# Two chained attention layers with residual adds and a range-checked fallback

A Trainium2 kernel in Tile, and a series of changes to it. Each change is traced through the code, then its result is given.

The kernel runs two attention layers per image. With 16 halves of 256 rows, `NI` is (8, 16), `PER_LAYER` is 128 and `PER_IMAGE` is 256 steps. TensorE multiplies, ScalarE takes the exponentials without a maximum and writes high float32r parts, and VectorE forms the low parts and adds up the second layer's denominators; DMAs move rows, and `general_path` runs if a range check fails. Side work is filed with `put` under a step and a slot "a" or "b", and additions can be deferred in `later_sums`. Large temporaries get their place from `wide`, which picks the permitted key with the smallest planned end in `free_at`; the framework then makes a new tile wait until the slot's earlier tile has had its last read. From step 8 on `tc.manual_schedule()` is in force.

## The inputs

The reference program's inputs, by name, type and shape:

~~~text
x: float32 [4, 64, 64, 256]
L0_conv_Wq: float32 [256, 32]
L0_conv_bq: float32 [32]
L0_conv_Wk: float32 [256, 32]
L0_conv_bk: float32 [32]
L0_conv_Wv: float32 [256, 256]
L0_conv_bv: float32 [256]
L0_conv_gamma: float32 []
L1_conv_Wf: float32 [256, 32]
L1_conv_bf: float32 [32]
L1_conv_Wg: float32 [256, 32]
L1_conv_bg: float32 [32]
L1_conv_Wh: float32 [256, 128]
L1_conv_bh: float32 [128]
L1_conv_Wo: float32 [128, 256]
L1_conv_bo: float32 [256]
~~~

## The kernel

This version passes the check below. Parts that the changes do not touch are left out, as marked.

~~~python
from contextlib import ExitStack
import concourse.bass as bass
import concourse.tile as tile
from concourse import mybir
from concourse.masks import make_identity
from concourse._compat import with_exitstack
F32 = mybir.dt.float32
F32R = mybir.dt.float32r
I32 = mybir.dt.int32
AF = mybir.ActivationFunctionType
ALU = mybir.AluOpType
AX = mybir.AxisListType
P = 128
QB = 512
QB0 = 256
NT = QB // P
S = 32
DOWN = 2.0**-13
EPS = 2.0**-12
UP = 2.0**12
AHEAD = 3
OUT_AT = "5a 6b 11a 12b 13b 14b"
FIRST_OUT_AT = "2a 3a 5a 5b 5b 6b"
MOVED_AT = 1
KEEP, AHEAD_OF = 3, 1.0
Q_AHEAD = 6
VALUES_FROM = {7: 7 * 16 + 5, 6: 6 * 16 + 9}
VALUES_AT = [(0, ())] + [(2 * j - 2, (3, 7)) for j in range(1, 6)] + [(10, (1, 5, 9)), (13, (1, 5, 9))]
WIDE = 8
MANUAL_FROM = 8
SEEN_FROM, SEEN_EVERY = 17, 6
SPLIT1 = (0, 2, 4, 6, 8, 10, 12, 14)
MOVED_LAST = (2, 3, 4, 5, 6, 7, 8)
WHOLE_LAST = (12, 14)
MOVED_SUMS = (3, 5, 7, 9, 11, 14)
SUM_MIN, SUM_MAX, VALUE_MAX, GAMMA_MAX = 2.0**-64, 2.0**96, 2.0**16, 2.0**14
def general_path(tc, x, w0, w1, wo, bo, gamma, out):
    nc = tc.nc
    B, N, C = x.shape
    NCC, NB, NI = C // P, N // QB, N // (2 * P)
    D = w0[0].shape[1]
    CV = (w0[4].shape[1], w1[4].shape[1])
    with ExitStack() as ctx:
        const = ctx.enter_context(tc.tile_pool(name="g_const", bufs=1))
        data = ctx.enter_context(tc.tile_pool(name="g_data", bufs=1))
        work = ctx.enter_context(tc.tile_pool(name="g_work", bufs=2))
        ps_st = ctx.enter_context(tc.tile_pool(name="g_ps_st", bufs=2, space=bass.MemoryType.PSUM))
        ps_acc = ctx.enter_context(tc.tile_pool(name="g_ps_acc", bufs=1, space=bass.MemoryType.PSUM))
        ps_side = ctx.enter_context(tc.tile_pool(name="g_ps_side", bufs=2, space=bass.MemoryType.PSUM))
        ident = const.tile([P, P], F32, name="g_ident")
        make_identity(nc, ident)
        ones = const.tile([P, P], F32, name="g_ones")
        nc.vector.memset(ones, 1.0)
        sel = const.tile([P, P], F32, name="g_sel")
        nc.vector.memset(sel, 0.0)
# ... lines 56 to 58 left out
        for l, (q_w, q_b, k_w, k_b, v_w, v_b) in enumerate((w0, w1)):
# ... lines 60 to 62 left out
            ):
                w_sb = const.tile([P, NCC, P], F32, name=f"g_w{what}{l}")
                nc.vector.memset(w_sb, 0.0)
                b_sb = const.tile([P, 1], F32, name=f"g_b{what}{l}")
# ... lines 67 to 73 left out
            v_sb = const.tile([P, NCC, CV[l]], F32, name=f"g_wv{l}")
            nc.sync.dma_start(v_sb, v_w.rearrange("(c p) d -> p c d", p=P))
            wv.append(v_sb)
            vb_sb = const.tile([P, CV[l]], F32, name=f"g_bv{l}")
            nc.sync.dma_start(vb_sb, v_b.partition_broadcast(P))
            bv.append(vb_sb)
        wo_sb = const.tile([P, C], F32, name="g_wo")
        nc.sync.dma_start(wo_sb, wo)
        bo_sb = const.tile([P, C], F32, name="g_bo")
        nc.sync.dma_start(bo_sb, bo.partition_broadcast(P))
        gamma_sb = const.tile([P, 1], F32, name="g_gamma")
        nc.sync.dma_start(gamma_sb, gamma.partition_broadcast(P))
        def side_psum(name):
            return ps_side.tile([P, QB], F32, tag="g_side", name=name)
        with tc.For_i(0, B, 1, name="g_images") as b:
            xT = []
            for j in range(NB):
                x_nat = work.tile([P, NT, C], F32, tag="g_x_nat", name=f"g_x_nat_{j}")
                src = x[bass.ds(b, 1), j * QB : (j + 1) * QB, :].rearrange("b (t p) c -> p (b t) c", p=P)
                nc.sync.dma_start(x_nat, src)
                xT.append(data.tile([P, NCC, QB], F32, tag="g_xT", bufs=NB, name=f"g_xT_{j}"))
# ... lines 95 to 99 left out
            for l in range(2):
                q_t, k_t, v_t = [], [], []
                for j in range(NB):
                    for dst, w_sb, b_sb, what in ((q_t, wq[l], bq[l], "q"), (k_t, wk[l], bk[l], "k")):
                        dst.append(data.tile([P, QB], F32, tag=f"g_{what}", bufs=NB, name=f"g_{what}_{l}_{j}"))
# ... lines 105 to 108 left out
                    v_t.append(data.tile([P, NT, CV[l]], F32, tag=f"g_v{l}", bufs=NB, name=f"g_v_{l}_{j}"))
# ... lines 110 to 117 left out
                for j in range(NB):
                    m8 = work.tile([P, NT, NB], F32, tag="g_m8", name=f"g_m8_{l}_{j}")
                    diag = work.tile([P, NT, P], F32, tag="g_diag", name=f"g_diag_{l}_{j}")
                    for t in range(NT):
# ... lines 122 to 128 left out
                        m = work.tile([P, 1], F32, tag="g_m", name=f"g_m_{l}_{j}_{t}")
# ... lines 130 to 134 left out
                    acc = ps_acc.tile([P, NCC, QB], F32, tag="g_acc", name=f"g_acc_{l}_{j}")
                    p_sum = work.tile([P, 2, QB], F32, tag="g_p_sum", name=f"g_p_sum_{l}_{j}")
                    for i in range(NI):
                        st = ps_st.tile([P, 2, QB], F32, tag="g_st", name=f"g_st_{l}_{j}_{i}")
# ... lines 139 to 145 left out
                        p = work.tile([P, 2, QB], F32, tag="g_p", name=f"g_p_{l}_{j}_{i}")
# ... lines 147 to 164 left out
                    r = work.tile([P, QB], F32, tag="g_r", name=f"g_r_{l}_{j}")
                    nc.vector.reciprocal(r, ps)
                    o_sb = work.tile([P, NCC, QB], F32, tag="g_o", name=f"g_o_{l}_{j}")
# ... lines 168 to 173 left out
                    y = work.tile([P, NT, C], F32, tag="g_y", name=f"g_y_{j}")
# ... lines 175 to 186 left out
def fast_path(ctx: ExitStack, tc: tile.TileContext, x, w0, w1, wo, bo, gamma, out, off):
    nc = tc.nc
    B, N, C = x.shape
    NCC = C // P
    NB = N // QB
    D = w0[0].shape[1]
    CV = (w0[4].shape[1], w1[4].shape[1])
    W = C + 2
    ROW = C + 4
    assert C == 2 * P and CV == (C, P) and D == 32 and N % QB == 0
    G = (4, 2)
    NQ = (N // QB0, N // QB)
    NI = (N // (G[0] * P), N // (G[1] * P))
    NS = QB0 // P
    NH = N // QB0
    split = [[l == 0 or i in SPLIT1 for i in range(NI[l])] for l in range(2)]
    V1 = NI[1] - sum(split[1])
    PER_LAYER = NQ[0] * NI[0]
    PER_IMAGE = 2 * PER_LAYER
    assert NQ[1] * NI[1] == PER_LAYER
    const = ctx.enter_context(tc.tile_pool(name="const", bufs=1))
    data = ctx.enter_context(tc.tile_pool(name="data", bufs=1))
    work = ctx.enter_context(tc.tile_pool(name="work", bufs=2))
    dram = ctx.enter_context(tc.tile_pool(name="dram", bufs=1, space=bass.MemoryType.DRAM))
    ps_main = ctx.enter_context(tc.tile_pool(name="ps_main", bufs=1, space=bass.MemoryType.PSUM))
    ps_side = ctx.enter_context(tc.tile_pool(name="ps_side", bufs=2, space=bass.MemoryType.PSUM))
    turned = {}
    def load_squares(key, tokens):
        t = work.tile([P, NCC, QB0], F32, tag="squares", bufs=2, name="squares_" + "_".join(map(str, key)))
        for c in range(NCC):
            for a in range(P // S):
                ch = c * P + a * S
                nc.sync.dma_start(
                    t[a * S : (a + 1) * S, c, :].rearrange("j (b i) -> j b i", i=S),
                    tokens[:, ch : ch + S].rearrange("(b j) i -> j b i", j=S),
                )
        turned[key] = t
    def load_half(b, h):
        if b < B and h < NH:
            load_squares((b, 0, h), x[b, h * QB0 : (h + 1) * QB0, :])
    rows = {}
    LEAD_BUFS = sum(split[1])
    LEAD = V1 // NS
    def load_first(h):
        if h < NH:
            tiles = []
            for n in range(h * NS, (h + 1) * NS):
                tiles.append(data.tile([P, C], F32, tag="v1", bufs=V1, name=f"x_nat_{n}"))
                nc.sync.dma_start(tiles[-1], x[0, n * P : (n + 1) * P, :])
            rows[0, 0, h] = (tiles, ident)
    ident = work.tile([P, NT, QB0], F32, tag="moved", bufs=1, name="ident")[:, 0, :P]
    for h in range(LEAD):
        load_first(h)
    make_identity(nc, ident)
    ident_dram = dram.tile([P, P], F32, name="ident_dram")
    nc.sync.dma_start(ident_dram, ident)
    ones = const.tile([P, 1], F32, name="ones")
    nc.vector.memset(ones, 1.0)
    quarters = const.tile([P, NT], F32, name="quarters")
    nc.vector.memset(quarters, 0.0)
    for t in range(NT):
        nc.vector.memset(quarters[t * S : (t + 1) * S, t : t + 1], 1.0)
    inverse = const.tile([P, 2, N // P], F32, name="inverse")
    seen_v = const.tile([P, 2, NH], F32, name="seen_v")
    down = const.tile([P, 1], F32, name="down")
    nc.vector.memset(down, -DOWN)
    nc.vector.memset(seen_v, 0.0)
    wqk, bqk, wv = [], [], []
    bv1 = const.tile([P, 1], F32, name="bv1")
    gamma_sb = const.tile([P, 1], F32, name="gamma")
    wo_sb = const.tile([P, C], F32, name="wo")
    for l, (q_w, q_b, k_w, k_b, v_w, v_b) in enumerate((w0, w1)):
        queue = (nc.scalar, nc.gpsimd)[l]
        w_sb = work.tile([P, NCC, 2 * D], F32, tag="small", bufs=4, name=f"wqk_whole{l}")
        b_sb = const.tile([P, 1], F32, name=f"bqk{l}")
# ... lines 262 to 264 left out
        w_parts = const.tile([P, NCC, 4 * D], F32R, name=f"wqk{l}")
        high, low = w_parts[:, :, : 2 * D], w_parts[:, :, 2 * D :]
        nc.scalar.copy(high, w_sb)
        nc.vector.tensor_sub(low, w_sb, high.bitcast(F32))
        wqk.append(w_parts)
        bqk.append(b_sb)
        v_sb = const.tile([P, NCC, CV[l]], F32, name=f"wv{l}")
        queue.dma_start(v_sb, v_w.rearrange("(c p) d -> p c d", p=P))
        wv.append(v_sb)
    nc.gpsimd.dma_start(bv1, w1[5].rearrange("(c o) -> c o", o=1))
    nc.gpsimd.dma_start(wo_sb, wo)
    nc.gpsimd.dma_start(gamma_sb, gamma.partition_broadcast(P))
    def side_psum(name):
        return ps_side.tile([P, QB], F32, tag="side", name=name)
    v0 = []
    for j in range(NB):
        forms = {}
        for what, col in (("h", 1.0), ("l", 0.0), ("d", -EPS)):
            t = const.tile([P, NT, ROW], F32R, tag=f"v0{what}_{j}", name=f"v0{what}_{j}")
# ... lines 284 to 287 left out
    bias = dram.tile([2, C], F32, name="bias")
    def bias_unit():
        rows = work.tile([P, C], F32, tag="small", bufs=4, name="bias_v")
# ... lines 291 to 293 left out
        wide_bias = work.tile([P, P], F32, tag="small", bufs=4, name="wide_bias")
# ... lines 295 to 298 left out
        rows = work.tile([P, C], F32, tag="small", bufs=4, name="bias_o")
# ... lines 300 to 306 left out
    now = [-1]
    def put(n, slot, *stages):
        todo.setdefault((n, slot), []).extend(stages)
    def lead_psum(key, name, tag):
        if key < (0, 0, 2 * AHEAD):
            return ps_main.tile([P, QB], F32, tag=tag, name=name)
        return side_psum(name)
    def transpose_stages(b, l, h):
        key = (b, l, h)
        lead = b == l == 0 and h % 2 == 1
        def turn():
            tag = "v1_parts" if lead else "xT"
            xT[key] = data.tile([P, NCC, QB0], F32, tag=tag, bufs=LEAD_BUFS if lead else 1, name=f"xT_{b}_{l}_{h}")
# ... lines 320 to 330 left out
        def cut():
            x_parts[key] = [
                (data if lead else work).tile(
                    [P, NCC, QB0],
                    F32R,
                    tag="v1_parts" if lead else "squares",
                    bufs=LEAD_BUFS if lead else 2,
                    name=f"x{what}_{b}_{l}_{h}",
                )
                for what in "hl"
            ]
            nc.scalar.copy(x_parts[key][0], xT[key])
        def rest():
            nc.vector.tensor_sub(x_parts[key][1], xT[key], x_parts[key][0].bitcast(F32))
            if b == l == 0:
                load_first(h + LEAD)
        return turn, cut, rest
    def qk_stages(b, l, h):
# ... lines 349 to 354 left out
        def multiply():
            t["ps"] = side_psum(f"psqk_{b}_{l}_{h}")[:, :QB0]
            for c in range(NCC):
                for n in range(2):
                    nc.tensor.matmul(
                        t["ps"],
                        wqk[l][:, c, :],
                        x_parts[key][n][:, c, :],
                        start=(c == n == 0),
                        stop=(c == NCC - 1 and n == 1),
                    )
        def take():
            t["parts"] = data.tile(
                [P, QB0],
                F32R,
                tag="v1_parts" if lead else "qk_parts",
                bufs=LEAD_BUFS if lead else 1,
                name=f"qk_parts_{b}_{l}_{h}",
            )
            nc.scalar.copy(t["parts"][bottom, :].bitcast(F32), t["ps"][top, :])
        def add():
            whole = t["parts"][bottom, :].bitcast(F32)
            nc.vector.scalar_tensor_tensor(whole, t["ps"][bottom, :], bqk[l][bottom, :], whole, ALU.add, ALU.add)
        def cut():
            nc.scalar.copy(t["parts"][top, :], t["parts"][bottom, :].bitcast(F32))
        def rest():
            parts = t["parts"]
            nc.vector.tensor_sub(parts[bottom, :], parts[bottom, :].bitcast(F32), parts[top, :].bitcast(F32))
            if part == 0:
                qk_dram[b, l, j] = dram.tile([2, 2, D, QB], F32, name=f"qk_dram_{b}_{l}_{j}")
# ... lines 385 to 387 left out
            if b == l == 0:
                near = parts.rearrange("(h w d) n -> h w d n", h=2, w=2)
                load_k(b, l, j, cols, near)
                if h == 0:
                    load_q(b, l, j, cols, near)
        return multiply, take, add, cut, rest
    def v_stages(b, l, h):
        key = (b, l, h)
# ... lines 396 to 398 left out
        def multiply():
            t["ps"] = ps = lead_psum(key, f"psv_{b}_{l}_{h}", "pair")[:, : NS * CV[l]].rearrange("p (t c) -> p t c", c=CV[l])
            for n in range(NS):
                for c in range(NCC):
                    nc.tensor.matmul(
                        ps[:, n, :],
                        xT[key][:, c, n * P : (n + 1) * P],
                        wv[l][:, c, :],
                        start=(c == 0),
                        stop=(c == NCC - 1),
                    )
        def look(high, seen):
            ps = side_psum(f"look_{b}_{h}").rearrange("p (t c) -> p t c", c=C)
            nc.scalar.activation(ps, high.bitcast(F32), AF.Abs, accum_out=seen)
        def take():
            ps = t["ps"]
            seen = seen_v[:, l, h : h + 1]
            if cut_v:
                if l == 0:
                    tiles = slice(part * NS, (part + 1) * NS)
                    t["forms"] = [v0[j][what][:, tiles, :C] for what in ("h", "l", "d")]
                else:
                    v = data.tile([P, 3 * NS, P], F32R, tag="v1_parts", bufs=sum(split[1]), name=f"v_{b}_{h}")
                    t["forms"] = [v[:, n * NS : (n + 1) * NS, :] for n in range(3)]
                    v_t[b, h] = dict(zip("hld", t["forms"]))
                if b == B - 1 and h in WHOLE_LAST and l == 1:
                    v_whole[h] = (
                        const.tile([P, G[1], P], F32, tag=kept_whole, name=f"v_whole_{h}")
                        if h == NH - 2
                        else work.tile([P, G[1], P], F32, tag="whole", bufs=1, name=f"v_whole_{h}")
                    )
                    nc.scalar.copy(v_whole[h], ps)
                nc.scalar.activation(t["forms"][0], ps, AF.Copy, scale=1.0 - DOWN)
                if b == l == 0:
                    put(SEEN_FROM + SEEN_EVERY * h, "b", lambda: look(t["forms"][0], seen))
                else:
                    nc.scalar.activation(t["forms"][1], ps, AF.Abs, accum_out=seen)
            else:
                v_t[b, h] = data.tile([P, G[1], P], F32, tag="v1", bufs=V1, name=f"v_{b}_{h}")
                nc.scalar.copy(v_t[b, h], ps)
                nc.scalar.activation(ps, ps, AF.Abs, accum_out=seen)
        def rest():
            if cut_v:
                high, low, d = t["forms"]
                nc.vector.scalar_tensor_tensor(d, high.bitcast(F32), -1.0 - EPS, t["ps"], ALU.mult, ALU.add)
                nc.vector.scalar_tensor_tensor(low, d.bitcast(F32), UP, high.bitcast(F32), ALU.mult, ALU.add)
        return multiply, take, rest
    def project_stages(b, l, h):
        return transpose_stages(b, l, h), qk_stages(b, l, h), v_stages(b, l, h)
    def load_rows(dst, parts, which, order):
        for n, h in enumerate(order):
            nc.gpsimd.dma_start(dst[n * D : (n + 1) * D, :], parts[h, which])
    def load_q(b, l, j, cols=slice(0, QB), parts=None):
        if (b, l, j) not in q_t:
            q_t[b, l, j] = data.tile([P, QB], F32R, tag="q", bufs=2, name=f"q_{b}_{l}_{j}")
        parts = qk_dram[b, l, j].bitcast(F32R) if parts is None else parts
        load_rows(q_t[b, l, j][:, cols], parts, 0, (0, 0, 1, 1))
    def load_k(b, l, j, cols=slice(0, QB), parts=None):
        if (b, l, j) not in k_t:
            k_t[b, l, j] = data.tile([P, QB], F32R, tag="k", bufs=NB, name=f"k_{b}_{l}_{j}")
        parts = qk_dram[b, l, j].bitcast(F32R) if parts is None else parts
        load_rows(k_t[b, l, j][:, cols], parts, 1, (0, 1, 0, 1))
    def nothing():
        pass
    moved_until, in_slot = [0.0, 0.0], {}
    last_block = B * PER_IMAGE - NI[1]
    free_at = {n: -1.0 for n in range(WIDE)}
    free_at.update({(j, what): -1.0 for j in (NB - 2, NB - 1) for what in "hld"})
# ... lines 467 to 469 left out
    def wide(name, until, dtype=F32):
        step = now[0] % PER_IMAGE - PER_LAYER
        until_step = until - (now[0] - now[0] % PER_IMAGE) - PER_LAYER
        def may_have(k):
            if isinstance(k, int):
                return True
            if isinstance(k, str):
                return step >= 0 and now[0] // PER_IMAGE == B - 1
            if dtype != F32R or step < 0:
                return False
            return now[0] // PER_IMAGE == B - 1 or until_step < VALUES_FROM[k[0]]
        which = min((k for k in free_at if may_have(k)), key=free_at.get)
        free_at[which] = until
        while any(held is not None and held == in_slot.get(which) for _, _, _, held in later_sums):
            later_sums.pop(0)[2]()
        in_slot[which] = name
        if isinstance(which, str):
            return const.tile([P, NT, QB0], dtype, tag=which, name=name)
        if not isinstance(which, int):
            return v0[which[0]][which[1]][:, :, :C]
        return work.tile([P, NT, QB0], dtype, tag=f"wide{which}", bufs=1, name=name)
    def small(name):
        return work.tile([P, C], F32, tag="small", bufs=4, name=name)
    class Step:
        def __init__(self, b, l, j, i):
            self.n = b * PER_IMAGE + l * PER_LAYER + j * NI[l] + i
            self.b, self.l, self.j, self.i = b, l, j, i
            self.first, self.last = i == 0, i == NI[l] - 1
            self.split = split[l][i]
            self.of_last = self.n >= last_block
            if self.of_last and i in WHOLE_LAST:
                self.split = False
            self.late = self.of_last
            self.moved = MOVED_LAST if self.of_last else MOVED_SUMS
            self.key = f"{b}_{l}_{j}_{i}"
        def scores(self):
            b, l, j, i = self.b, self.l, self.j, self.i
            n = 2 * QB // G[l]
            q0 = j * n % QB
            index = j * NI[1] + i
            in_pair = index > 0 and index % 2 == 0 if l == 1 else b > 0 and j == i == 0
            tag = "pair" if in_pair else "st"
            st = ps_main.tile([P, G[l], n], F32, tag=tag, name=f"st_{self.key}")
            for g in range(G[l]):
                kt = G[l] * i + g
                nc.tensor.matmul(
                    st[:, g, :],
                    k_t[b, l, kt // NT][:, kt % NT * P : (kt % NT + 1) * P],
                    q_t[b, l, j * n // QB][:, q0 : q0 + n],
                    start=True,
                    stop=True,
                )
            s_flat = st.rearrange("p g n -> p (g n)").rearrange("p (a n) -> p a n", n=QB0)
            if self.split:
                self.high = wide(f"high_{self.key}", self.n + 0.6, F32R)
                nc.scalar.activation(self.high, s_flat, AF.Exp, bias=down)
            kept = self.n - 0.3 if l == 0 else self.n + 1.8
            if l == 1 and i in self.moved:
                a = self.moved.index(i) % 2 if self.late else 0
                moved_until[a] = max(moved_until[a], self.n - 0.4) + 2.3
                kept = max(kept, moved_until[a])
            self.p = wide(f"p_{self.key}", kept)
            nc.scalar.activation(self.p, s_flat, AF.Exp)
        def move_sum(self):
            b, j, i = self.b, self.j, self.i
            if self.l == 1 and i in self.moved:
                order, both = self.moved.index(i), 1 + self.late
                if order < both:
                    tag = accumulators[2 * (j % 2) + order] if self.late else "moved"
                    pool = const if self.late else work
                    moved_sums[b, j, order] = pool.tile(
# ... lines 541 to 547 left out
        def cut_low(self):
            if self.split:
                self.low = wide(f"low_{self.key}", self.n + 0.7, F32R)
                nc.vector.tensor_sub(self.low, self.p, self.high.bitcast(F32))
        def cut_both(self):
            if self.split:
                self.d = wide(f"d_{self.key}", self.n + (1.0 if self.l == 0 else 1.9), F32R)
                nc.vector.scalar_tensor_tensor(
                    self.d, self.low.bitcast(F32), -UP, self.high.bitcast(F32), ALU.mult, ALU.add
                )
        def add_up(self, p_sum):
            if self.l == 0 or self.i in self.moved:
                return
            kept = [i for i in range(NI[1]) if i not in self.moved]
            if self.i == kept[0]:
                first_p.append(self.p)
                return
            def issue():
                other = first_p.pop(0) if self.i == kept[1] else p_sum
                nc.vector.tensor_add(p_sum, other, self.p)
            later_sums.append((1.15, self.n + (KEEP if self.n < last_block else 0), issue, f"p_{self.key}"))
        def products_first(self, acc, s, what):
# ... lines 570 to 573 left out
            for g in range(G[0]):
# ... lines 575 to 580 left out
                )
        def products_second(self, acc, parts, halves=(slice(0, QB // QB0),), between=None):
            v = v_t[self.b, self.i]
            if self.of_last and self.i in v_whole:
# ... lines 585 to 604 left out
    def out_rows(b, j, s):
        row = j * QB0 + s * P
        return out[b, row : row + P, :]
    def take_first(b, j, acc, o, s):
        o.append(work.tile([P, W], F32, tag="o", name=f"o_{b}_{j}_{s}"))
        nc.scalar.activation(o[s], acc[2 * s][:, :W], AF.Copy, scale=1.0 + EPS)
    def end_first(b, j, acc, o, n_next):
# ... lines 612 to 616 left out
        def residual(s):
            def issue():
                n = j * NS + s
                g = work.tile([P, 1], F32, tag="g", name=f"g_{key}_{s}")
                nc.vector.reciprocal(inverse[:, 0, n : n + 1], o[s][:, C : C + 1])
                nc.vector.tensor_mul(g, inverse[:, 0, n : n + 1], gamma_sb)
                x_new = small(f"x1_{key}_{s}")
                if j == NQ[0] - 1:
                    if s == 0:
                        rows[b, 1, NH - 1] = ([], idents.pop(b))
                    rows[b, 1, NH - 1][0].append(x_new)
                nc.vector.scalar_tensor_tensor(x_new, o[s][:, :C], g, x_old[s], ALU.mult, ALU.add)
                if part == 0 and s == 0:
                    x1_dram[b, jj] = dram.tile([QB, C], F32, name=f"x1_dram_{b}_{jj}")
                row = part * QB0 + s * P
                if j < NQ[0] - 1:
                    nc.sync.dma_start(x1_dram[b, jj][row : row + P, :], x_new)
                nc.gpsimd.dma_start(out_rows(b, j, s), x_new, accum_op=ALU.add)
            return issue
        if j < NQ[0] - 1:
            put(n_next + 1, "b", residual(0))
            put(n_next + 2, "b", residual(1))
        else:
            put(n_next, "a", residual(0))
            put(n_next, "b", residual(1))
    def take_first_two(b, j, acc):
        o = []
        for h in range(QB // QB0):
            o.append(work.tile([P, W], F32, tag="o", name=f"o_{b}_{j}_{h}"))
            nc.scalar.activation(o[h][:, :QB0], acc[0][:, h * QB0 : (h + 1) * QB0], AF.Copy, scale=1.0 + EPS)
        return o
    def end_second(b, j, acc, p_sum, o, n_next):
        key = f"{b}_{j}"
        sums = [None]
        def add_moved():
            nc.vector.tensor_add(p_sum, p_sum, moved_sums[b, j, 0])
        def fold():
            sums[0] = data.tile([P, QB], F32, tag="xT", bufs=1, name=f"sums_{key}")
            nc.vector.tensor_add(sums[0].rearrange("p (a n) -> p a n", n=QB0), p_sum[:, :NS, :], p_sum[:, NS:, :])
        wait = j < NQ[1] - 1
        if not wait:
            while later_sums:
                later_sums.pop(0)[2]()
        for h in range(QB // QB0):
            nc.vector.tensor_add(o[h][:, :QB0], o[h][:, :QB0], acc[1][:, h * QB0 : (h + 1) * QB0])
        held = {}
        def store():
            held["dram"] = dram.tile([P, QB], F32, name=f"sums_dram_{key}")
            nc.sync.dma_start(held["dram"], sums[0])
        def gather():
            held["rows"] = data.tile([P, NT, P], F32, tag="xT", bufs=1, name=f"rows_{key}")
            for t in range(NT):
                part = held["dram"][:, t * P : (t + 1) * P].rearrange("(g r) q -> r g q", r=S)
                nc.sync.dma_start(held["rows"][t * S : (t + 1) * S, :, :], part)
        def add_rows():
            rows = held["rows"]
            nc.vector.tensor_add(rows[:, : NT // 2, :], rows[:, : NT // 2, :], rows[:, NT // 2 :, :])
            nc.vector.tensor_add(rows[:, 0, :], rows[:, 0, :], rows[:, 1, :])
        n = j * NT
        def count():
            held["ps"] = ps = side_psum(f"ps_sums_{key}")
            nc.tensor.matmul(ps[:, :NT], held["rows"][:, 0, :], quarters, start=True, stop=True)
        def divide():
            nc.vector.reciprocal(inverse[:, 1, n : n + NT], held["ps"][:, :NT])
        def output(h):
            def multiply():
                held[h] = ps = side_psum(f"pso_{key}_{h}").rearrange("p (s c) -> p s c", c=C)
                for s in range(NS):
                    nc.tensor.matmul(ps[:, s, :], o[h][:, s * P : (s + 1) * P], wo_sb, start=True, stop=True)
            def give():
                for s in range(NS):
                    t = h * NS + s
                    y = small(f"y_{key}_{t}")
                    nc.scalar.activation(y, held[h][:, s, :], AF.Copy, scale=inverse[:, 1, n + t : n + t + 1])
                    row = j * QB + t * P
                    nc.gpsimd.dma_start(out[b, row : row + P, :], y, accum_op=ALU.add)
            return multiply, give
        out_at = OUT_AT if wait else FIRST_OUT_AT
        if wait:
            put(n_next + MOVED_AT, "b", lambda: later_sums.append((1.15, n_next + 3, add_moved, None)))
            put(n_next + MOVED_AT, "b", lambda: later_sums.append((0.6, n_next + 4, fold, f"p_sum_{b}_{j}")))
        else:
            put(n_next, "b", add_moved)
            put(n_next + 1, "b", fold)
        out_at = out_at.split()
        put_all(n_next, " ".join(out_at[:3]), (store, gather, add_rows))
        count_at, *outputs_at = [int(at[:-1]) for at in out_at[-3:]]
        put(n_next + count_at, "b", count)
        put(n_next + count_at + 1, "a", divide)
        for h, at in enumerate(outputs_at):
            multiply, give = output(h)
            put(n_next + at, "b", multiply)
            put(n_next + at + 1, "b", give)
    ending = {}
    def load_last_rows():
        ending["x"] = []
        for h in range(QB // QB0):
            t = work.tile([P, NS, C], F32, tag="squares", bufs=2, name=f"x_last_{h}")
            row = N - QB + h * QB0
            nc.sync.dma_start(t, out[B - 1, row : row + QB0, :].rearrange("(s p) c -> p s c", p=P))
            ending["x"] += [t[:, n, :] for n in range(NS)]
    def last_sums(p_sum):
        for p in (steps[-2].p, moved_sums[B - 1, NQ[1] - 1, 0], steps[-1].p):
            nc.vector.tensor_add(p_sum, p_sum, p)
        ending["sums"] = sums = data.tile([P, QB], F32, tag="xT", bufs=1, name="sums_last")
        nc.vector.tensor_add(sums.rearrange("p (a n) -> p a n", n=QB0), p_sum[:, :NS, :], p_sum[:, NS:, :])
    def last_denominators():
        ps = side_psum("ps_last")
        for t in range(NT):
            nc.tensor.matmul(
                ps[:, t : t + 1], ending["sums"][:, t * P : (t + 1) * P], ones[:, :1], start=True, stop=True
            )
        nc.vector.reciprocal(inverse[:, 1, -NT:], ps[:, :NT])
        in_range(inverse[:, 1, -NT:])
        nc.vector.tensor_scalar(low, size, 1.0, None, ALU.is_lt)
    def count_off():
        count = side_psum("count")[:1, :1]
        nc.tensor.matmul(count, ones, low, start=True, stop=True)
        nc.scalar.copy(off, count)
    def last_outputs(acc, o):
        halves = range(QB // QB0)
        ps = [ps_main.tile([P, 2, QB], F32, tag=("st", "pair")[h], name=f"pso_last_{h}") for h in halves]
# ... lines 739 to 750 left out
    def run(stages):
        for u in stages:
            u()
# ... lines 754 to 760 left out
    where = {(s.b, s.l, s.j, s.i): n for n, s in enumerate(steps)}
    def put_all(n, at, stages):
        for where, stage in zip(at.split(), stages):
            put(n + int(where[:-1]), where[-1], stage)
    def put_half(n, b, h, at):
        (turn, cut, rest), qk, v = project_stages(b, 1, h)
        load = nothing if h == NH - 1 else lambda: load_squares((b, 1, h), x1_rows(b, h))
        put_all(n, at, (load, turn, cut, rest, qk[0], qk[1], qk[2], qk[3], qk[4], v[0], v[1], v[2]))
    def put_next(n, b, h, at):
        (turn, cut, rest), qk, v = project_stages(b, 0, h)
        def keep():
            turn()
            xT_dram[b, h] = dram.tile([P, NCC, QB0], F32, name=f"xT_dram_{b}_{h}")
            nc.sync.dma_start(xT_dram[b, h], xT[b, 0, h])
        load = lambda: load_half(b, h)
        put_all(n, at, (load, keep, cut, rest, qk[0], qk[1], qk[2], qk[3], qk[4]))
    def put_values(m, b, h):
        v = v_stages(b, 0, h)
        def fetch():
            xT[b, 0, h] = work.tile([P, NCC, QB0], F32, tag="squares", bufs=2, name=f"xT_again_{b}_{h}")
            nc.sync.dma_start(xT[b, 0, h], xT_dram[b, h])
        put(m - 3, "a", fetch)
        put(m, "b", v[0])
        put(m + 1, "a", v[1])
        put(m + 1, "b", v[2])
    idents = {}
    def load_ident(b):
        idents[b] = work.tile([P, P], F32, tag="ident", bufs=1, name=f"ident_{b}")
        nc.sync.dma_start(idents[b], ident_dram)
    def plan(n, b, l, j):
# ... lines 791 to 796 left out
        if l == 1:
            if j == 0:
                put_half(n, b, NH - 1, "2b 3a 3b 4a 5b 6a 6b 6b 7a 7b 8a 8b")
            if b + 1 < B:
                if j == 0:
                    put_next(n, b + 1, NH - 1, "9b 11a 11b 12a 13b 14a 14b 14b 15b")
                else:
                    first, at = VALUES_AT[j]
                    for k, m in enumerate(at):
                        put_values(n + m, b + 1, first + k)
    def x1_rows(b, h):
        jj, part = divmod(h, QB // QB0)
        return x1_dram[b, jj][part * QB0 : (part + 1) * QB0, :]
    steps[0].scores()
    steps[1].scores()
# ... lines 812 to 814 left out
    keys = [(b, l, j) for b in range(B) for l in range(2) for j in range(NB)][NB:]
    acc, p_sum, o = None, None, []
    tensor_clock, vector_clock = 0.0, 0.0
    put(1, "b", bias_unit)
    size = const.tile([P, 1], F32, name="size")
    low = const.tile([P, 1], F32, name="low")
    def in_range(sums_inverse):
        n = sums_inverse.shape[-1]
        good = small("good")[:, :n]
        nc.vector.tensor_scalar(good, sums_inverse, 1.0 / SUM_MAX, None, ALU.is_ge)
        nc.vector.scalar_tensor_tensor(good, sums_inverse, 1.0 / SUM_MIN, good, ALU.is_le, ALU.mult)
        nc.vector.tensor_reduce(low, good, AX.X, ALU.min)
        nc.vector.tensor_mul(size, size, low)
    def sizes():
        nc.vector.tensor_mul(size, gamma_sb, gamma_sb)
        nc.vector.tensor_scalar(size, size, GAMMA_MAX**2, None, ALU.is_le)
    def seen_values(l):
        good = small("good")[:, :NH]
        nc.vector.tensor_scalar(good, seen_v[:, l, :], VALUE_MAX, None, ALU.is_le)
        nc.vector.tensor_reduce(low, good, AX.X, ALU.min)
        nc.vector.tensor_mul(size, size, low)
    put(PER_LAYER - 14, "b", sizes)
    for b in range(B):
        put(b * PER_IMAGE + PER_LAYER - 12, "b", lambda: seen_values(0))
        put(b * PER_IMAGE + PER_LAYER + 5, "b", lambda: in_range(inverse[:, 0, :]))
        put(b * PER_IMAGE + PER_LAYER + NI[1] + 6, "b", lambda: seen_values(1))
        if b < B - 1:
            put((b + 1) * PER_IMAGE + NI[0] + 2, "b", lambda: in_range(inverse[:, 1, :]))
    put(last_block + 13, "b", lambda: in_range(inverse[:, 1, :-NT]))
    put(last_block + 10, "b", load_last_rows)
    for n, s in enumerate(steps):
        if s.first:
            plan(n, s.b, s.l, s.j)
    ordered = ExitStack()
    for n, s in enumerate(steps):
        now[0] = n
        b, l, j = s.b, s.l, s.j
        if n == last_block:
            tc.mark_branch_hint_location("in_range", "LikelyTaken", mybir.ALL_ENGINES)
        if n == MANUAL_FROM:
            ordered.enter_context(tc.manual_schedule())
        if s.first:
            o = []
            acc = [ps_main.tile([P, QB], F32, tag=f"acc{a}", name=f"acc{a}_{b}_{l}_{j}") for a in range(2)]
            if l == 0:
                pair = ps_main.tile([P, 2, QB], F32, tag="pair", name=f"acc_pair_{b}_{j}")
                acc += [pair[:, a, :] for a in range(2)]
            if l == 1:
                p_sum = wide(f"p_sum_{b}_{j}", n + NI[1] + MOVED_AT + 2.5)
        if l == 0 and s.i == NI[0] - 3:
            x_res[b, j] = []
            for t in range(NS):
                x_res[b, j].append(small(f"x_res_{b}_{j}_{t}"))
                row = (j * NS + t) * P
                nc.sync.dma_start(x_res[b, j][t], x[b, row : row + P, :])
                nc.sync.dma_start(out_rows(b, j, t), bias[1, :].partition_broadcast(P))
        if l == 0 and s.i == NI[0] - 2:
            for t in range(NS):
                nc.gpsimd.dma_start(x_res[b, j][t], bias[0, :].partition_broadcast(P), accum_op=ALU.add)
        ahead = steps[n + Q_AHEAD] if n + Q_AHEAD < len(steps) else None
        if ahead is not None and ahead.first:
            k = (ahead.b, ahead.l, ahead.j * (QB0, QB)[ahead.l] // QB)
            if k not in q_t:
# ... lines 878 to 948 left out
def tile_two_attention_layers(tc: tile.TileContext, *args):
    nc = tc.nc
    with tc.tile_pool(name="flag", bufs=1) as pool:
        off = pool.tile([1, 1], I32, name="off")
        fast_path(tc, *args, off)
        flag = nc.values_load(off[0:1, 0:1], min_val=0, max_val=4 * P, skip_runtime_bounds_check_because="a count")
        with tc.If(flag < 1, preferred_fallthrough_block=False, label="in_range") as usual:
            pass
        with usual.Else():
            general_path(tc, *args)
_INS = [
# ... lines 960 to 963 left out
def kernel(**inputs):
# ... lines 965 to 969 left out
    for name in _INS:
# ... lines 971 to 974 left out
        a[name] = nc.dram_tensor(f"in_{name}", v.shape, mybir.dt.from_np(v.dtype), kind="ExternalInput").ap()
    shape = inputs["x"].shape
    out = nc.dram_tensor("out", shape, F32, kind="ExternalOutput").ap()
# ... lines 978 to 993 left out
~~~

## The check

Each version is built for the chip and then run in the instruction-level simulator with its race detector on. The run must end, and the outputs must be finite and agree with the reference within bounds. A version can fail by a data race (a PSUM bank conflict among them), a semaphore race, a deadlock, NaN or inf, wrong values, a read of memory that it has not written, or a refusal by the build. The simulator fills memory that was never written with NaN and refuses most reads of bytes that still belong to an earlier tile. Tile gives a tile its slot at its first write; tiles of one tag take their slots in the order in which the code first writes them, while other ready work may be reordered; a deadlock over slots is found when the kernel is built.

## Change 1, to the kernel above

~~~diff
--- before.py
+++ after.py
@@ -21,6 +21,7 @@
 AHEAD = 3
 OUT_AT = "5a 6b 11a 12b 13b 14b"
 FIRST_OUT_AT = "2a 3a 5a 5b 5b 6b"
+LATE_OUT_AT = "9b 10b 12b"
 MOVED_AT = 1
 KEEP, AHEAD_OF = 3, 1.0
 Q_AHEAD = 6
@@ -29,9 +30,10 @@
 WIDE = 8
 MANUAL_FROM = 8
 SEEN_FROM, SEEN_EVERY = 17, 6
-SPLIT1 = (0, 2, 4, 6, 8, 10, 12, 14)
+SPLIT1 = (0, 2, 4, 5, 7, 9, 10, 12, 14)
 MOVED_LAST = (2, 3, 4, 5, 6, 7, 8)
 WHOLE_LAST = (12, 14)
+MOVED_IMAGE = (2, 3, 5, 6, 8, 9, 11, 12)
 MOVED_SUMS = (3, 5, 7, 9, 11, 14)
 SUM_MIN, SUM_MAX, VALUE_MAX, GAMMA_MAX = 2.0**-64, 2.0**96, 2.0**16, 2.0**14
 def general_path(tc, x, w0, w1, wo, bo, gamma, out):
@@ -425,7 +427,7 @@
                     v_whole[h] = (
                         const.tile([P, G[1], P], F32, tag=kept_whole, name=f"v_whole_{h}")
                         if h == NH - 2
-                        else work.tile([P, G[1], P], F32, tag="whole", bufs=1, name=f"v_whole_{h}")
+                        else work.tile([P, G[1], P], F32, tag="moved", bufs=1, name=f"v_whole_{h}")
                     )
                     nc.scalar.copy(v_whole[h], ps)
                 nc.scalar.activation(t["forms"][0], ps, AF.Copy, scale=1.0 - DOWN)
@@ -499,8 +501,8 @@
             self.of_last = self.n >= last_block
             if self.of_last and i in WHOLE_LAST:
                 self.split = False
-            self.late = self.of_last
-            self.moved = MOVED_LAST if self.of_last else MOVED_SUMS
+            self.late = b == B - 1 and l == 1
+            self.moved = MOVED_LAST if self.of_last else MOVED_IMAGE if self.late else MOVED_SUMS
             self.key = f"{b}_{l}_{j}_{i}"
         def scores(self):
             b, l, j, i = self.b, self.l, self.j, self.i
@@ -675,7 +677,13 @@
         n = j * NT
         def count():
             held["ps"] = ps = side_psum(f"ps_sums_{key}")
-            nc.tensor.matmul(ps[:, :NT], held["rows"][:, 0, :], quarters, start=True, stop=True)
+            if "rows" in held:
+                nc.tensor.matmul(ps[:, :NT], held["rows"][:, 0, :], quarters, start=True, stop=True)
+                return
+            for t in range(NT):
+                nc.tensor.matmul(
+                    ps[:, t : t + 1], sums[0][:, t * P : (t + 1) * P], ones[:, :1], start=True, stop=True
+                )
         def divide():
             nc.vector.reciprocal(inverse[:, 1, n : n + NT], held["ps"][:, :NT])
         def output(h):
@@ -691,7 +699,7 @@
                     row = j * QB + t * P
                     nc.gpsimd.dma_start(out[b, row : row + P, :], y, accum_op=ALU.add)
             return multiply, give
-        out_at = OUT_AT if wait else FIRST_OUT_AT
+        out_at = OUT_AT if wait and b < B - 1 else LATE_OUT_AT if wait else FIRST_OUT_AT
         if wait:
             put(n_next + MOVED_AT, "b", lambda: later_sums.append((1.15, n_next + 3, add_moved, None)))
             put(n_next + MOVED_AT, "b", lambda: later_sums.append((0.6, n_next + 4, fold, f"p_sum_{b}_{j}")))
@@ -699,7 +707,7 @@
             put(n_next, "b", add_moved)
             put(n_next + 1, "b", fold)
         out_at = out_at.split()
-        put_all(n_next, " ".join(out_at[:3]), (store, gather, add_rows))
+        put_all(n_next, " ".join(out_at[:-3]), (store, gather, add_rows))
         count_at, *outputs_at = [int(at[:-1]) for at in out_at[-3:]]
         put(n_next + count_at, "b", count)
         put(n_next + count_at + 1, "a", divide)
@@ -833,14 +841,14 @@
         nc.vector.tensor_scalar(good, seen_v[:, l, :], VALUE_MAX, None, ALU.is_le)
         nc.vector.tensor_reduce(low, good, AX.X, ALU.min)
         nc.vector.tensor_mul(size, size, low)
-    put(PER_LAYER - 14, "b", sizes)
+    put(PER_LAYER - NI[0], "b", sizes)
     for b in range(B):
         put(b * PER_IMAGE + PER_LAYER - 12, "b", lambda: seen_values(0))
         put(b * PER_IMAGE + PER_LAYER + 5, "b", lambda: in_range(inverse[:, 0, :]))
         put(b * PER_IMAGE + PER_LAYER + NI[1] + 6, "b", lambda: seen_values(1))
         if b < B - 1:
             put((b + 1) * PER_IMAGE + NI[0] + 2, "b", lambda: in_range(inverse[:, 1, :]))
-    put(last_block + 13, "b", lambda: in_range(inverse[:, 1, :-NT]))
+    put(last_block + 12, "b", lambda: in_range(inverse[:, 1, :-NT]))
     put(last_block + 10, "b", load_last_rows)
     for n, s in enumerate(steps):
         if s.first:
~~~

The change rewrites `SPLIT1` with nine steps, moves `v_whole_12` to tag `moved`, applies `MOVED_IMAGE`, const accumulators and an on-chip `count` to blocks 0 to 6 of the last image's second layer, and shifts `sizes` and the final `in_range`. Two things are to be checked: whether `size` is written by `sizes` before `seen_values(0)` first multiplies it, and whether the seven `v1` slots serve `load_first` with `LEAD` three.

`put(PER_LAYER - NI[0], "b", sizes)` files `sizes` under step 128 - 8 = 120. `seen_values(0)` of image 0 stays under `PER_LAYER - 12`, step 116. Only `sizes` fills `size` from other data, `gamma_sb`; `seen_values` and `in_range` both end in `nc.vector.tensor_mul(size, size, low)`. Both steps lie past `MANUAL_FROM`, and VectorE's queue is strict FIFO by the Trainium skill (PSUM — Partial Sum Buffer). The multiplication at 116 therefore reads `size` four steps before anything has written it.

Nine split steps leave `V1` = 16 - 9 = 7 slots, and `LEAD` = 7 // 2 = 3 halves put six `x_nat` tiles into them. `rest` of half h loads half h + 3 only after `turn` of half h, so four tiles stay and two arrive. Six of seven slots are in use, and this place holds.

The read of `size` is what breaks. On a chip, step 120 would overwrite the product, so only image 0's first value check would be lost; the simulator refuses the read itself.

Verdict: it reads memory that it has not written, or goes out of bounds.

Result: the version read memory that it had not written, or went out of bounds.

~~~text
RuntimeError: Attempt to read data for sbuf tensor size_468 (id: 99) accessed memory that's uninitialized
~~~

## Change 2, to the kernel above

~~~diff
--- before.py
+++ after.py
@@ -30,8 +30,8 @@
 MANUAL_FROM = 8
 SEEN_FROM, SEEN_EVERY = 17, 6
 SPLIT1 = (0, 2, 4, 6, 8, 10, 12, 14)
-MOVED_LAST = (2, 3, 4, 5, 6, 7, 8)
-WHOLE_LAST = (12, 14)
+MOVED_LAST = (2, 3, 4, 5, 6, 7)
+WHOLE_LAST = (10, 12, 14)
 MOVED_SUMS = (3, 5, 7, 9, 11, 14)
 SUM_MIN, SUM_MAX, VALUE_MAX, GAMMA_MAX = 2.0**-64, 2.0**96, 2.0**16, 2.0**14
 def general_path(tc, x, w0, w1, wo, bo, gamma, out):
@@ -425,7 +425,7 @@
                     v_whole[h] = (
                         const.tile([P, G[1], P], F32, tag=kept_whole, name=f"v_whole_{h}")
                         if h == NH - 2
-                        else work.tile([P, G[1], P], F32, tag="whole", bufs=1, name=f"v_whole_{h}")
+                        else work.tile([P, G[1], P], F32, tag="whole", bufs=2, name=f"v_whole_{h}")
                     )
                     nc.scalar.copy(v_whole[h], ps)
                 nc.scalar.activation(t["forms"][0], ps, AF.Copy, scale=1.0 - DOWN)
~~~

The change shortens `MOVED_LAST` by step 8, adds step 10 to `WHOLE_LAST`, and gives tag `whole` two buffers. Two things are to be checked: whether `v_whole_10` and `v_whole_12` each keep their own slot until the last block's products have read them, and whether step 8's `p` stays in its wide slot until `add_up`'s deferred addition has put it into `p_sum`.

`take` makes `v_whole[h]` for the last image's second layer where h is in `WHOLE_LAST`, and 10, 12 and 14 are all in `SPLIT1`. Half 14 equals `NH - 2` and goes to `const`. Halves 10 and 12 are the only tiles of tag `whole`, each first written once, and `bufs=2` gives one slot to each. Neither can displace the other before `products_second` reads it in step 10 or 12.

Step 8 is no longer in `self.moved`, so `add_up` runs on with `kept` = 0, 1, 8 to 15. Step 1's addition writes `p_sum` first, and `later_sums.pop(0)` keeps that order. Step 8's entry carries `f"p_{self.key}"`, the name `wide` stored in `in_slot`; before `wide` hands that slot on, its `while` issues the addition.

Slots are not short either. At step 8's `d`, the tiles planned past step 8 are `p_sum`, the `p` of steps 6 to 9, `high` and `low`: seven. The last image's second layer has eight slots and thirteen `const` tags plus six `v0` places for F32R, and step 10 asks for no `high`, `low` or `d`.

Verdict: it passes the check.

Result: the version passed the check.

## Change 3, to the kernel above

~~~diff
--- before.py
+++ after.py
@@ -29,9 +29,10 @@
 WIDE = 8
 MANUAL_FROM = 8
 SEEN_FROM, SEEN_EVERY = 17, 6
-SPLIT1 = (0, 2, 4, 6, 8, 10, 12, 14)
+SPLIT1 = (0, 2, 3, 5, 7, 9, 11, 12, 14)
 MOVED_LAST = (2, 3, 4, 5, 6, 7, 8)
 WHOLE_LAST = (12, 14)
+MOVED_IMAGE = (2, 3, 5, 6, 8, 9, 11, 12)
 MOVED_SUMS = (3, 5, 7, 9, 11, 14)
 SUM_MIN, SUM_MAX, VALUE_MAX, GAMMA_MAX = 2.0**-64, 2.0**96, 2.0**16, 2.0**14
 def general_path(tc, x, w0, w1, wo, bo, gamma, out):
@@ -425,7 +426,7 @@
                     v_whole[h] = (
                         const.tile([P, G[1], P], F32, tag=kept_whole, name=f"v_whole_{h}")
                         if h == NH - 2
-                        else work.tile([P, G[1], P], F32, tag="whole", bufs=1, name=f"v_whole_{h}")
+                        else work.tile([P, G[1], P], F32, tag="moved", bufs=1, name=f"v_whole_{h}")
                     )
                     nc.scalar.copy(v_whole[h], ps)
                 nc.scalar.activation(t["forms"][0], ps, AF.Copy, scale=1.0 - DOWN)
~~~

The change rewrites `SPLIT1` with nine steps, defines `MOVED_IMAGE`, and places `v_whole_12` under tag `moved` instead of `whole`. Two things are to be checked: whether the `v1` and `v1_parts` slots, now seven and nine, suit the order of their first writes and releases, and whether no `moved_sums` tile needs the single `moved` slot while `v_whole_12` is still to be read.

`v1` now has seven slots and `v1_parts` nine, one per half of layer 1, written in half order and last read in that order by block 7. `LEAD` = 3 puts six `x_nat` tiles into seven slots. Both tags suit. `self.late` is still `self.of_last`, so blocks 0 to 6 of the last image open `moved_sums` in `moved`, whose slot `v_whole_12` keeps until step `last_block` + 12. That is a circle, but an earlier image meets another first.

In its layer-1 block 7, `until_step` at step 11 is past `VALUES_FROM[7]` = 117, so `wide` has eight slots. Two `scores()` calls precede the loop, so step 12's `high` and `p` come before step 11's `d`. The ends, from the block's start, are `p_sum` 19.5; `p` of steps 9 to 12: 11.8, 11.8, 14.1, 13.8; `high` of 12: 12.6; `low` and `high` of 11: 11.7 and 11.6.

`min` picks step 11's `high`. `cut_both` reads `self.high` to write `self.d`: `d` waits for `high`'s release, and `high` waits for `d`'s instruction.

Verdict: it deadlocks.

Result: the version deadlocked.

~~~text
DeadlockException: Deadlock detected!
Tile d_0_1_7_11_9294 (needed by I-9295, InstTensorScalarPtr from kernel.py::556) is waiting for a slot of tag 'wide3' of pool 'work' (bufs=1); all of that tag's slots are held by high_0_1_7_11_9250.
Tile high_0_1_7_14_9317 (needed by I-9318, InstActivation from kernel.py::526) is waiting for a slot of tag 'wide6' of pool 'work' (bufs=1); all of that tag's slots are held by high_0_1_7_12_9280.
Tile k_1_0_7_9346 (needed by I-9347, InstDMACopy from kernel.py::451) is waiting for a slot of tag 'k' of pool 'data' (bufs=8); all of that tag's slots are held by k_0_1_7_7311, k_1_0_0_9081, k_1_0_1_9104, k_1_0_2_9146, k_1_0_3_9185, k_1_0_4_9227, k_1_0_5_9263, k_1_0_6_9307.
If the tiles on a line above must be live at the same time, raise bufs= for their tag or give some of them another tag.
[cut]
~~~

## Change 4, to the kernel above

~~~diff
--- before.py
+++ after.py
@@ -21,6 +21,7 @@
 AHEAD = 3
 OUT_AT = "5a 6b 11a 12b 13b 14b"
 FIRST_OUT_AT = "2a 3a 5a 5b 5b 6b"
+LATE_OUT_AT = "9b 10b 12b"
 MOVED_AT = 1
 KEEP, AHEAD_OF = 3, 1.0
 Q_AHEAD = 6
@@ -32,6 +33,7 @@
 SPLIT1 = (0, 2, 4, 6, 8, 10, 12, 14)
 MOVED_LAST = (2, 3, 4, 5, 6, 7, 8)
 WHOLE_LAST = (12, 14)
+MOVED_IMAGE = (2, 3, 5, 6, 8, 9, 11, 12)
 MOVED_SUMS = (3, 5, 7, 9, 11, 14)
 SUM_MIN, SUM_MAX, VALUE_MAX, GAMMA_MAX = 2.0**-64, 2.0**96, 2.0**16, 2.0**14
 def general_path(tc, x, w0, w1, wo, bo, gamma, out):
@@ -425,7 +427,7 @@
                     v_whole[h] = (
                         const.tile([P, G[1], P], F32, tag=kept_whole, name=f"v_whole_{h}")
                         if h == NH - 2
-                        else work.tile([P, G[1], P], F32, tag="whole", bufs=1, name=f"v_whole_{h}")
+                        else work.tile([P, G[1], P], F32, tag="moved", bufs=1, name=f"v_whole_{h}")
                     )
                     nc.scalar.copy(v_whole[h], ps)
                 nc.scalar.activation(t["forms"][0], ps, AF.Copy, scale=1.0 - DOWN)
@@ -499,8 +501,8 @@
             self.of_last = self.n >= last_block
             if self.of_last and i in WHOLE_LAST:
                 self.split = False
-            self.late = self.of_last
-            self.moved = MOVED_LAST if self.of_last else MOVED_SUMS
+            self.late = b == B - 1 and l == 1
+            self.moved = MOVED_LAST if self.of_last else MOVED_IMAGE if self.late else MOVED_SUMS
             self.key = f"{b}_{l}_{j}_{i}"
         def scores(self):
             b, l, j, i = self.b, self.l, self.j, self.i
@@ -675,7 +677,13 @@
         n = j * NT
         def count():
             held["ps"] = ps = side_psum(f"ps_sums_{key}")
-            nc.tensor.matmul(ps[:, :NT], held["rows"][:, 0, :], quarters, start=True, stop=True)
+            if "rows" in held:
+                nc.tensor.matmul(ps[:, :NT], held["rows"][:, 0, :], quarters, start=True, stop=True)
+                return
+            for t in range(NT):
+                nc.tensor.matmul(
+                    ps[:, t : t + 1], sums[0][:, t * P : (t + 1) * P], ones[:, :1], start=True, stop=True
+                )
         def divide():
             nc.vector.reciprocal(inverse[:, 1, n : n + NT], held["ps"][:, :NT])
         def output(h):
@@ -691,7 +699,7 @@
                     row = j * QB + t * P
                     nc.gpsimd.dma_start(out[b, row : row + P, :], y, accum_op=ALU.add)
             return multiply, give
-        out_at = OUT_AT if wait else FIRST_OUT_AT
+        out_at = OUT_AT if wait and b < B - 1 else LATE_OUT_AT if wait else FIRST_OUT_AT
         if wait:
             put(n_next + MOVED_AT, "b", lambda: later_sums.append((1.15, n_next + 3, add_moved, None)))
             put(n_next + MOVED_AT, "b", lambda: later_sums.append((0.6, n_next + 4, fold, f"p_sum_{b}_{j}")))
@@ -699,7 +707,7 @@
             put(n_next, "b", add_moved)
             put(n_next + 1, "b", fold)
         out_at = out_at.split()
-        put_all(n_next, " ".join(out_at[:3]), (store, gather, add_rows))
+        put_all(n_next, " ".join(out_at[:-3]), (store, gather, add_rows))
         count_at, *outputs_at = [int(at[:-1]) for at in out_at[-3:]]
         put(n_next + count_at, "b", count)
         put(n_next + count_at + 1, "a", divide)
@@ -833,14 +841,14 @@
         nc.vector.tensor_scalar(good, seen_v[:, l, :], VALUE_MAX, None, ALU.is_le)
         nc.vector.tensor_reduce(low, good, AX.X, ALU.min)
         nc.vector.tensor_mul(size, size, low)
-    put(PER_LAYER - 14, "b", sizes)
+    put(PER_LAYER - NI[0], "b", sizes)
     for b in range(B):
         put(b * PER_IMAGE + PER_LAYER - 12, "b", lambda: seen_values(0))
         put(b * PER_IMAGE + PER_LAYER + 5, "b", lambda: in_range(inverse[:, 0, :]))
         put(b * PER_IMAGE + PER_LAYER + NI[1] + 6, "b", lambda: seen_values(1))
         if b < B - 1:
             put((b + 1) * PER_IMAGE + NI[0] + 2, "b", lambda: in_range(inverse[:, 1, :]))
-    put(last_block + 13, "b", lambda: in_range(inverse[:, 1, :-NT]))
+    put(last_block + 12, "b", lambda: in_range(inverse[:, 1, :-NT]))
     put(last_block + 10, "b", load_last_rows)
     for n, s in enumerate(steps):
         if s.first:
~~~

The change keeps `SPLIT1`, moves `v_whole_12` to tag `moved`, gives the last image's second layer `MOVED_IMAGE` sums, const accumulators and an on-chip `count`, and shifts `sizes` and the final `in_range`. Two things are to be checked: whether no `moved_sums` tile claims the `moved` slot while `v_whole_12` is live, and whether `sizes` writes `size` before any `seen_values` call reads it.

`self.late` becomes `b == B - 1 and l == 1`, and `move_sum` takes `"moved"` only when `self.late` is false. Layer 0 opens no moved sum, so no `moved_sums` tile of the last image uses that slot. The previous image's last one, block 7, is read by `add_moved` at `n_next`. `v_whole_12` needs half 12 of the last image's first-layer result, which comes from block 12, past step 96 of that image. The slot is free by then, and this place holds.

`put(PER_LAYER - NI[0], "b", sizes)` files `sizes` under 128 - 8 = 120. `put(b * PER_IMAGE + PER_LAYER - 12, "b", lambda: seen_values(0))` gives 116 for image 0. `seen_values` ends in `nc.vector.tensor_mul(size, size, low)`, which reads `size`; the memory behind the `const` tile has no earlier writer, since `sizes` stands at 120 and the first `in_range` at 133.

At step 116 VectorE thus multiplies bytes that nothing wrote, and the simulator refuses that. On a chip, `sizes` would replace the product four steps later and drop image 0's first-layer value check with it.

Verdict: it reads memory that it has not written, or goes out of bounds.

Result: the version read memory that it had not written, or went out of bounds.

~~~text
RuntimeError: Attempt to read data for sbuf tensor size_472 (id: 101) accessed memory that's uninitialized
~~~

## Change 5, to the kernel above

~~~diff
--- before.py
+++ after.py
@@ -29,9 +29,10 @@
 WIDE = 8
 MANUAL_FROM = 8
 SEEN_FROM, SEEN_EVERY = 17, 6
-SPLIT1 = (0, 2, 4, 6, 8, 10, 12, 14)
+SPLIT1 = (0, 2, 4, 6, 8, 10, 12, 13, 14)
 MOVED_LAST = (2, 3, 4, 5, 6, 7, 8)
 WHOLE_LAST = (12, 14)
+MOVED_IMAGE = (2, 3, 5, 6, 8, 9, 11, 12)
 MOVED_SUMS = (3, 5, 7, 9, 11, 14)
 SUM_MIN, SUM_MAX, VALUE_MAX, GAMMA_MAX = 2.0**-64, 2.0**96, 2.0**16, 2.0**14
 def general_path(tc, x, w0, w1, wo, bo, gamma, out):
@@ -425,7 +426,7 @@
                     v_whole[h] = (
                         const.tile([P, G[1], P], F32, tag=kept_whole, name=f"v_whole_{h}")
                         if h == NH - 2
-                        else work.tile([P, G[1], P], F32, tag="whole", bufs=1, name=f"v_whole_{h}")
+                        else work.tile([P, G[1], P], F32, tag="moved", bufs=1, name=f"v_whole_{h}")
                     )
                     nc.scalar.copy(v_whole[h], ps)
                 nc.scalar.activation(t["forms"][0], ps, AF.Copy, scale=1.0 - DOWN)
~~~

The change adds step 13 to `SPLIT1`, defines `MOVED_IMAGE`, and places `v_whole_12` under tag `moved` instead of `whole`. Two things are to be checked: whether the single `moved` slot is free for every `moved_sums` tile first written between `v_whole_12` and its last read, and whether `wide` finds slots for the `high`, `low` and `d` tiles of the consecutive split steps 12 to 14.

`self.late` stays `self.of_last`, so blocks 0 to 6 of the last image open `moved_sums` in tag `moved`. `v_whole_12` keeps that single slot until step 12 of the last block, so those sums can never get it. This is a circle in the last image; earlier images come first in the code.

In layer 1, block 7 of an earlier image, `until_step` at steps 12 to 14 is past `VALUES_FROM[7]` = 117, so `wide` has eight slots. Two `scores()` calls precede the loop, so step 14's `high` and `p` are asked for before step 13's `d`. Seven tiles end late: `p_sum` 19.5, `p` of 11 to 14 at 14.1, 13.8, 14.8 and 16.4, `d` of 12 at 13.9, `high` of 14 at 14.6. One slot is left for step 13's `high` (13.6) and `low` (13.7).

With those two in place, step 14's `p` lands on `high` and step 13's `d` on `low`. `cut_both` reads both to write `d`; `low` is released only after that read, and `d` cannot be written before the release. Step 14's `p` waits behind.

Verdict: it deadlocks.

Result: the version deadlocked.

~~~text
DeadlockException: Deadlock detected!
Tile p_0_1_7_14_9323 (needed by I-9324, InstActivation from kernel.py::533) is waiting for a slot of tag 'wide0' of pool 'work' (bufs=1); all of that tag's slots are held by high_0_1_7_13_9301.
Tile d_0_1_7_13_9332 (needed by I-9333, InstTensorScalarPtr from kernel.py::556) is waiting for a slot of tag 'wide3' of pool 'work' (bufs=1); all of that tag's slots are held by low_0_1_7_13_9316.
Tile st_1_0_0_0_9359 (needed by I-9360, InstMatmult from kernel.py::516) is waiting for a slot of tag 'pair' of pool 'ps_main' (bufs=1); all of that tag's slots are held by st_0_1_7_14_9318.
If the tiles on a line above must be live at the same time, raise bufs= for their tag or give some of them another tag.
  line 981, in kernel: with tile.TileContext(nc) as tc:
~~~

## Change 6, to the kernel above

~~~diff
--- before.py
+++ after.py
@@ -21,6 +21,7 @@
 AHEAD = 3
 OUT_AT = "5a 6b 11a 12b 13b 14b"
 FIRST_OUT_AT = "2a 3a 5a 5b 5b 6b"
+LATE_OUT_AT = "9b 10b 12b"
 MOVED_AT = 1
 KEEP, AHEAD_OF = 3, 1.0
 Q_AHEAD = 6
@@ -29,9 +30,10 @@
 WIDE = 8
 MANUAL_FROM = 8
 SEEN_FROM, SEEN_EVERY = 17, 6
-SPLIT1 = (0, 2, 4, 6, 8, 10, 12, 14)
+SPLIT1 = (0, 2, 3, 5, 7, 9, 11, 12, 14)
 MOVED_LAST = (2, 3, 4, 5, 6, 7, 8)
 WHOLE_LAST = (12, 14)
+MOVED_IMAGE = (2, 3, 5, 6, 8, 9, 11, 12)
 MOVED_SUMS = (3, 5, 7, 9, 11, 14)
 SUM_MIN, SUM_MAX, VALUE_MAX, GAMMA_MAX = 2.0**-64, 2.0**96, 2.0**16, 2.0**14
 def general_path(tc, x, w0, w1, wo, bo, gamma, out):
@@ -425,7 +427,7 @@
                     v_whole[h] = (
                         const.tile([P, G[1], P], F32, tag=kept_whole, name=f"v_whole_{h}")
                         if h == NH - 2
-                        else work.tile([P, G[1], P], F32, tag="whole", bufs=1, name=f"v_whole_{h}")
+                        else work.tile([P, G[1], P], F32, tag="moved", bufs=1, name=f"v_whole_{h}")
                     )
                     nc.scalar.copy(v_whole[h], ps)
                 nc.scalar.activation(t["forms"][0], ps, AF.Copy, scale=1.0 - DOWN)
@@ -499,8 +501,8 @@
             self.of_last = self.n >= last_block
             if self.of_last and i in WHOLE_LAST:
                 self.split = False
-            self.late = self.of_last
-            self.moved = MOVED_LAST if self.of_last else MOVED_SUMS
+            self.late = b == B - 1 and l == 1
+            self.moved = MOVED_LAST if self.of_last else MOVED_IMAGE if self.late else MOVED_SUMS
             self.key = f"{b}_{l}_{j}_{i}"
         def scores(self):
             b, l, j, i = self.b, self.l, self.j, self.i
@@ -650,6 +652,10 @@
         sums = [None]
         def add_moved():
             nc.vector.tensor_add(p_sum, p_sum, moved_sums[b, j, 0])
+        def join_moved():
+            while any(held == f"p_sum_{b}_{j}" for _, _, _, held in later_sums):
+                later_sums.pop(0)[2]()
+            nc.gpsimd.dma_start(p_sum, moved_sums[b, j, 0], accum_op=ALU.add)
         def fold():
             sums[0] = data.tile([P, QB], F32, tag="xT", bufs=1, name=f"sums_{key}")
             nc.vector.tensor_add(sums[0].rearrange("p (a n) -> p a n", n=QB0), p_sum[:, :NS, :], p_sum[:, NS:, :])
@@ -675,7 +681,13 @@
         n = j * NT
         def count():
             held["ps"] = ps = side_psum(f"ps_sums_{key}")
-            nc.tensor.matmul(ps[:, :NT], held["rows"][:, 0, :], quarters, start=True, stop=True)
+            if "rows" in held:
+                nc.tensor.matmul(ps[:, :NT], held["rows"][:, 0, :], quarters, start=True, stop=True)
+                return
+            for t in range(NT):
+                nc.tensor.matmul(
+                    ps[:, t : t + 1], sums[0][:, t * P : (t + 1) * P], ones[:, :1], start=True, stop=True
+                )
         def divide():
             nc.vector.reciprocal(inverse[:, 1, n : n + NT], held["ps"][:, :NT])
         def output(h):
@@ -691,15 +703,18 @@
                     row = j * QB + t * P
                     nc.gpsimd.dma_start(out[b, row : row + P, :], y, accum_op=ALU.add)
             return multiply, give
-        out_at = OUT_AT if wait else FIRST_OUT_AT
+        out_at = OUT_AT if wait and b < B - 1 else LATE_OUT_AT if wait else FIRST_OUT_AT
         if wait:
-            put(n_next + MOVED_AT, "b", lambda: later_sums.append((1.15, n_next + 3, add_moved, None)))
+            if b == B - 1:
+                put(n_next + MOVED_AT, "b", lambda: later_sums.append((1.15, n_next + 3, add_moved, None)))
+            else:
+                put(n_next + 2, "a", join_moved)
             put(n_next + MOVED_AT, "b", lambda: later_sums.append((0.6, n_next + 4, fold, f"p_sum_{b}_{j}")))
         else:
             put(n_next, "b", add_moved)
             put(n_next + 1, "b", fold)
         out_at = out_at.split()
-        put_all(n_next, " ".join(out_at[:3]), (store, gather, add_rows))
+        put_all(n_next, " ".join(out_at[:-3]), (store, gather, add_rows))
         count_at, *outputs_at = [int(at[:-1]) for at in out_at[-3:]]
         put(n_next + count_at, "b", count)
         put(n_next + count_at + 1, "a", divide)
@@ -840,7 +855,7 @@
         put(b * PER_IMAGE + PER_LAYER + NI[1] + 6, "b", lambda: seen_values(1))
         if b < B - 1:
             put((b + 1) * PER_IMAGE + NI[0] + 2, "b", lambda: in_range(inverse[:, 1, :]))
-    put(last_block + 13, "b", lambda: in_range(inverse[:, 1, :-NT]))
+    put(last_block + 12, "b", lambda: in_range(inverse[:, 1, :-NT]))
     put(last_block + 10, "b", load_last_rows)
     for n, s in enumerate(steps):
         if s.first:
~~~

The change rewrites `SPLIT1`, moves `v_whole_12` to tag `moved`, gives the last image `MOVED_IMAGE` and `LATE_OUT_AT`, and in blocks 0 to 6 of earlier images adds the moved sum by an accumulating DMA in `join_moved`. Two things are to be checked: whether `fold` reads `p_sum` only after `join_moved` has added `moved_sums`, and whether every entry of `inverse[:, 1, :-NT]` is written before the final `in_range`.

`fold` enters `later_sums` at `n_next` + 1, slot "b", under `f"p_sum_{b}_{j}"`. `join_moved` is filed at `n_next` + 2, slot "a", and first pops entries until none carries that name, so `fold` has run by then; the accumulating DMA follows. Those denominators would miss six of sixteen steps. The 28 entries of `inverse[:, 1, :-NT]` are complete: block 6 divides at `last_block` + 10, and `in_range` stands at + 12.

Wrong sums would show only in a run, and the build stops earlier. In layer 1, block 7 of an image before the last, `until_step` at step 11 is past 117, so `wide` has eight slots. Steps 11 and 12 are both split, and two `scores()` calls precede the loop, so step 12's `high` and `p` come before step 11's `d`. The ends are `p_sum` 19.5; `p` of 9 to 12: 11.8, 11.8, 14.1, 13.8; `high` of 12: 12.6; `low` and `high` of 11: 11.7, 11.6.

The lowest is step 11's `high`. `d` needs that slot, yet `cut_both` reads `high` to write `d`, so neither can go first.

Verdict: it deadlocks.

Result: the version deadlocked.

~~~text
DeadlockException: Deadlock detected!
Tile d_0_1_7_11_9294 (needed by I-9295, InstTensorScalarPtr from kernel.py::557) is waiting for a slot of tag 'wide3' of pool 'work' (bufs=1); all of that tag's slots are held by high_0_1_7_11_9250.
Tile high_0_1_7_14_9317 (needed by I-9318, InstActivation from kernel.py::527) is waiting for a slot of tag 'wide6' of pool 'work' (bufs=1); all of that tag's slots are held by high_0_1_7_12_9280.
Tile k_1_0_7_9346 (needed by I-9347, InstDMACopy from kernel.py::452) is waiting for a slot of tag 'k' of pool 'data' (bufs=8); all of that tag's slots are held by k_0_1_7_7311, k_1_0_0_9081, k_1_0_1_9106, k_1_0_2_9147, k_1_0_3_9185, k_1_0_4_9227, k_1_0_5_9263, k_1_0_6_9307.
If the tiles on a line above must be live at the same time, raise bufs= for their tag or give some of them another tag.
[cut]
~~~
